# Transformer layer: half-step feed-forward blocks around per-token attention between heads

A Trainium2 kernel in raw Bass, and a series of changes to it. Each change is traced through the code, then its result is given.

The kernel walks 4096 tokens in `TILES` = 8 tiles of 512, and each tile passes through a normalization and feed-forward block, attention between the 16 heads of each token, and a second feed-forward block. Weights and activations are split into float32r high and low halves, so each product of a weight and an activation is three TensorE matmuls that accumulate in the PSUM tensors `acc` and `gu`. ScalarE makes the high halves, Silu, Exp and the sine tables; VectorE makes the low halves, normalization statistics, rotary embedding and attention sums; GpSimd computes the inverse roots and splits the attention weights. The sync queue loads tiles, stores outputs and streams weight slabs through two slots, and `w2t` is Hadamard-transformed on chip before the tile loop. Every order between engines is a counted semaphore, and many dependent VectorE instructions are chained through `s_dve`.

## The inputs

The reference program's inputs, by name, type and shape:

~~~text
L0_attn_x: float32 [4, 1024, 512]
L0_attn_wq: float32 [512, 512]
L0_attn_wk: float32 [512, 512]
L0_attn_wv: float32 [512, 512]
L0_attn_wo: float32 [512, 512]
L0_attn_inv_freq: float32 [16]
L0_ffn_W1: float32 [2048, 512]
L0_ffn_W2: float32 [512, 2048]
L0_ffn_W3: float32 [2048, 512]
~~~

## The kernel

This version passes the check below.

~~~python
from contextlib import ExitStack
import numpy as np
import concourse.bass as bass
from concourse import mybir
FP32 = mybir.dt.float32
FP32R = mybir.dt.float32r
ALU = mybir.AluOpType
ACT = mybir.ActivationFunctionType
AX = mybir.AxisListType
B, S, D, HID = 4, 1024, 512, 2048
HEADS = 16
HD = D // HEADS
NF = HD // 2
P = 128
TOK = 512
TILES = B * S // TOK
SUBS = TOK // P
KT = D // P
HT = HID // P
POS = S // P
EPS = 1e-5
DOWN_SCALE = 0.5 / float(np.sqrt(HID))
SCORE_SCALE = 1.0 / float(np.sqrt(HD))
Q, K, V, O = range(4)
ADDS_TILE = 4
class Count:
    def __init__(self, sem):
        self.sem, self.start, self.k = sem, 0, 0
    def mark(self, ins):
        ins.then_inc(self.sem, 1)
        self.k += 1
        return self.start + self.k
def wide(ap, dim, n):
    shape = list(ap.shape)
    shape[dim] = n
    return ap.broadcast_to(shape)
def build(nc, x, up_raw, w2t, attn_raw, inv_freq, hadamard, identity, out):
    ctx = ExitStack()
    with ctx:
        def sb(name, shape, dt=FP32):
            return ctx.enter_context(nc.sbuf_tensor(name, shape, dt))
        def sem(name):
            return ctx.enter_context(nc.semaphore(name))
        up_pairs = nc.dram_tensor("up_pairs", [HT, P, 2 * 2 * KT * P], FP32).ap()
        down_pairs = nc.dram_tensor("down_pairs", [HT, P, 2 * D], FP32).ap()
        w_attn = sb("w_attn", [P, 4, 2, KT, D], FP32R)
        w_up = sb("w_up", [P, 2, 2, 2, KT, P], FP32R)
        w_down = sb("w_down", [P, 2, 2, D], FP32R)
        xt = [sb(f"xt{i}", [P, 2, KT, TOK], FP32R) for i in range(2)]
        hid = sb("hid", [P, 2, 2, TOK], FP32R)
        gated = sb("gated", [P, 2, TOK])
        x_in = sb("x_in", [P, SUBS, D])
        x_mid = sb("x_mid", [P, SUBS, D])
        x_out = sb("x_out", [P, SUBS, D])
        tok = sb("tok", [P, 4 * SUBS, D])
        prod = sb("prod", [P, 2, 2 * HEADS * HD])
        scores = sb("scores", [P, HEADS, HEADS])
        head_max = sb("head_max", [P, HEADS])
        head_sum = sb("head_sum", [P, HEADS])
        cos_t = sb("cos_t", [P, TILES * SUBS, NF])
        sin_t = sb("sin_t", [P, TILES * SUBS, NF])
        ident = sb("ident", [P, P])
        hada = sb("hada", [P, P])
        freq = sb("freq", [P, NF])
        stats = sb("stats", [P, SUBS, 6])
        mean_var = sb("mean_var", [P, SUBS, 2])
        rstd = sb("rstd", [P, SUBS])
        eps = sb("eps", [P, SUBS])
        mixed = sb("mixed", [P, HEADS, HD])
        carrier = sb("carrier", [P, 64])
        minus_half = sb("minus_half", [P, SUBS])
        acc = ctx.enter_context(nc.psum_tensor("acc", [P, SUBS, TOK], FP32))
        gu = ctx.enter_context(nc.psum_tensor("gu", [P, 4, TOK], FP32))
        s_const = sem("s_const")
        s_w2 = sem("s_w2")
        s_x = sem("s_x")
        s_attn_raw = [sem(f"s_attn_raw{m}") for m in range(4)]
        s_up_raw = [sem(f"s_up_raw{i}") for i in range(2)]
        s_up_loaded = [sem(f"s_up_loaded{i}") for i in range(2)]
        s_down_loaded = [sem(f"s_down_loaded{i}") for i in range(2)]
        s_up_stored = [sem(f"s_up_stored{i}") for i in range(2)]
        s_down_stored = [sem(f"s_down_stored{i}") for i in range(2)]
        s_freq_out = sem("s_freq_out")
        s_tabs = sem("s_tabs")
        s_trig = sem("s_trig")
        s_angle = sem("s_angle")
        s_fwht = sem("s_fwht")
        s_had_ps = sem("s_had_ps")
        s_down_hi = sem("s_down_hi")
        s_down_lo = sem("s_down_lo")
        s_up_hi = sem("s_up_hi")
        s_up_lo = sem("s_up_lo")
        s_wattn = sem("s_wattn")
        s_up_done = sem("s_up_done")
        s_silu = sem("s_silu")
        s_h = sem("s_h")
        s_hid_hi = sem("s_hid_hi")
        s_hid_lo = sem("s_hid_lo")
        s_down_done = sem("s_down_done")
        s_added = sem("s_added")
        s_var = sem("s_var")
        s_eps = sem("s_eps")
        s_rstd = sem("s_rstd")
        s_ln = sem("s_ln")
        s_xt_ps = sem("s_xt_ps")
        s_xt_hi = sem("s_xt_hi")
        s_xt_lo = sem("s_xt_lo")
        s_wo = sem("s_wo")
        s_x2 = sem("s_x2")
        s_mid = sem("s_mid")
        s_qk = sem("s_qk")
        s_rope = sem("s_rope")
        s_v_ps = sem("s_v_ps")
        s_v = sem("s_v")
        s_shift = sem("s_shift")
        s_exp = sem("s_exp")
        s_attn = sem("s_attn")
        s_dve = sem("s_dve")
        s_pool = sem("s_pool")
        block = ctx.enter_context(nc.Block())
        LAST = TILES - 1
        x_v = x.rearrange("(i s p) d -> i p s d", p=P, s=SUBS)
        out_v = out.rearrange("(i s p) d -> i p s d", p=P, s=SUBS)
        @block.sync
        def _(sp):
            def up_slot(u):
                return w_up[:, u].rearrange("p a b c d -> p (a b c d)").bitcast(FP32)
            def down_slot(u):
                return w_down[:, u].rearrange("p a n -> p (a n)").bitcast(FP32)
            def slab(pairs, j):
                return pairs[bass.ds(j, 1)].rearrange("o p n -> p (o n)")
            sp.dma_start(tok[:], w2t.rearrange("a p n -> p a n")).then_inc(s_w2, 16)
            sp.dma_start(hada[:], hadamard).then_inc(s_const, 16)
            sp.dma_start(ident[:], identity).then_inc(s_const, 16)
            sp.dma_start(freq[:], wide(inv_freq.rearrange("(a f) -> a f", a=1), 0, P)).then_inc(s_freq_out, 16)
            sp.dma_start(x_in[:], x_v[0]).then_inc(s_x, 16)
            for j in range(2):
                sp.dma_start(prod[:, j, :], up_raw[j]).then_inc(s_up_raw[j], 16)
            for a in range(HT):
                sp.wait_ge(s_down_hi, a + 1)
                sp.wait_ge(s_down_lo, a + 1)
                sp.dma_start(down_pairs[a], down_slot(a % 2)).then_inc(s_down_stored[a % 2], 16)
            for u in range(2):
                sp.wait_ge(s_down_stored[u], 8 * HT)
            for m in range(4):
                sp.dma_start(tok[:, 4 * m:4 * m + 4, :], attn_raw[m]).then_inc(s_attn_raw[m], 16)
            for j in range(2):
                sp.dma_start(down_slot(j), down_pairs[j]).then_inc(s_down_loaded[j], 16)
            with sp.Fori(0, HT // 2 - 1) as jj:
                for u in range(2):
                    sp.wait_ge(s_up_hi, 2 * jj + u + 1)
                    sp.wait_ge(s_up_lo, 2 * jj + u + 1)
                    sp.dma_start(slab(up_pairs, 2 * jj + u), up_slot(u)).then_inc(s_up_stored[u], 16)
                    sp.dma_start(prod[:, u, :],
                                 slab(up_raw, 2 * jj + u + 2)).then_inc(s_up_raw[u], 16)
                    sp.wait_ge(s_down_done, 2 * jj + u + 1)
                    sp.dma_start(down_slot(u), slab(down_pairs, 2 * jj + u + 2)).then_inc(s_down_loaded[u], 16)
            for u in range(2):
                j = HT - 2 + u
                sp.wait_ge(s_up_hi, j + 1)
                sp.wait_ge(s_up_lo, j + 1)
                sp.dma_start(up_pairs[j], up_slot(u)).then_inc(s_up_stored[u], 16)
            for u in range(2):
                sp.wait_ge(s_up_stored[u], 8 * HT)
            def load_up(j, u):
                sp.dma_start(up_slot(u), slab(up_pairs, j)).then_inc(s_up_loaded[u], 16)
            def load_down(j, u):
                sp.dma_start(down_slot(u), slab(down_pairs, j)).then_inc(s_down_loaded[u], 16)
            def weights(b):
                with sp.Fori(0, HT // 2) as jj:
                    for u in range(2):
                        sp.wait_ge(s_up_done, HT * b + 2 * jj + u - 1)
                        load_up(2 * jj + u, u)
                        sp.wait_ge(s_down_done, HT * b + 2 * jj + u - 1)
                        load_down(2 * jj + u, u)
            sp.wait_ge(s_mid, 1)
            sp.dma_start(x_in[:], x_v[1]).then_inc(s_x, 16)
            def iteration(i, last):
                weights(2 * i - 1)
                if not last:
                    sp.wait_ge(s_mid, i + 1)
                    sp.dma_start(x_in[:].rearrange("p s d -> p s d"),
                                 x_v[bass.ds(i + 1, 1)].rearrange("o p s d -> p (o s) d")).then_inc(s_x, 16)
                weights(2 * i)
                sp.wait_ge(s_added, SUBS * (2 * i + 1))
                sp.dma_start(out_v[bass.ds(i - 1, 1)].rearrange("o p s d -> p (o s) d"), x_out[:]).then_inc(s_freq_out, 16)
            with sp.Fori(1, LAST) as i:
                iteration(i, False)
            iteration(LAST, True)
            weights(2 * TILES - 1)
            sp.wait_ge(s_added, SUBS * 2 * TILES)
            sp.dma_start(out_v[LAST], x_out[:]).then_inc(s_freq_out, 16)
            sp.wait_ge(s_freq_out, 16 * (TILES + 1))
        @block.tensor
        def _(pe):
            def products(o, w_hi, w_lo, m_hi, m_lo, first, last):
                nc.tensor.matmul(o, w_hi, m_hi, start=first, stop=False)
                nc.tensor.matmul(o, w_hi, m_lo, start=False, stop=False)
                return nc.tensor.matmul(o, w_lo, m_hi, start=False, stop=last)
            def up(n, u, X):
                for w in range(2):
                    for k in range(KT):
                        ins = products(gu[:, 2 * u + w, :], w_up[:, u, 0, w, k, :], w_up[:, u, 1, w, k, :],
                                       X[:, 0, k, :], X[:, 1, k, :], k == 0, k == KT - 1)
                ins.then_inc(s_up_done, 1)
            def down(n, u, first, last):
                pe.wait_ge(s_hid_lo, n + 1)
                for s in range(SUBS):
                    ins = products(acc[:, s, :], hid[:, u, 0, s * P:(s + 1) * P], hid[:, u, 1, s * P:(s + 1) * P],
                                   w_down[:, u, 0, :], w_down[:, u, 1, :], first, last)
                ins.then_inc(s_down_done, 1)
            def transposes(src, bank, ks):
                for k in ks:
                    for s in range(SUBS):
                        ins = nc.tensor.transpose(bank[:, k, s * P:(s + 1) * P], tok[:, src(s), k * P:(k + 1) * P], ident[:])
                    ins.then_inc(s_xt_ps, 1)
            def ffn(b, X, build, before_build=None, src=None, first_block=False):
                n0 = HT * b
                def slabs(j, jj, u, kind):
                    if kind == "up":
                        if first_block:
                            pe.wait_ge(s_up_hi, j + 1)
                            pe.wait_ge(s_up_lo, j + 1)
                        else:
                            pe.wait_ge(s_up_loaded[u], 16 * (HT // 2 * (b - 1) + jj + 1))
                    else:
                        pe.wait_ge(s_down_loaded[u], 16 * (HT // 2 * b + jj + 1))
                slabs(0, 0, 0, "up")
                up(n0, 0, X)
                slabs(1, 0, 1, "up")
                up(n0 + 1, 1, X)
                if not first_block:
                    pe.wait_ge(s_added, SUBS * b)
                else:
                    pe.wait_ge(s_down_lo, HT)
                    pe.wait_ge(s_down_hi, HT)
                slabs(0, 0, 0, "down")
                down(n0, 0, True, False)
                with pe.Fori(1, HT // 2) as jj:
                    for u in range(2):
                        slabs(2 * jj + u, jj, u, "up")
                        pe.wait_ge(s_h, n0 + 2 * jj + u - 1)
                        up(n0 + 2 * jj + u, u, X)
                        v = 1 - u
                        slabs(2 * jj + u - 1, jj - v, v, "down")
                        down(n0 + 2 * jj + u - 1, v, False, False)
                if build:
                    before_build()
                    pe.wait_ge(s_h, n0 + HT - 1)
                    transposes(src, gu, (0, 1))
                    pe.wait_ge(s_h, n0 + HT)
                    transposes(src, gu, (2, 3))
                slabs(HT - 1, HT // 2 - 1, 1, "down")
                down(n0 + HT - 1, 1, False, True)
            def project(m, o, X, s):
                for k in range(KT):
                    ins = products(o, X[:, 0, k, s * P:(s + 1) * P], X[:, 1, k, s * P:(s + 1) * P],
                                   w_attn[:, m, 0, k, :], w_attn[:, m, 1, k, :], k == 0, k == KT - 1)
                return ins
            def qkv(i, X, ln, build, first):
                pe.wait_ge(s_xt_lo, 4 * (build + 1))
                for s in range(SUBS):
                    if s < 2:
                        if not first:
                            pe.wait_ge(s_x2, SUBS * (i - 1) + 2 * s + 2)
                    else:
                        pe.wait_ge(s_rope, SUBS * i + s - 1)
                    for m in (Q, K):
                        ins = project(m, gu[:, 2 * (s % 2) + m, :], X, s)
                    ins.then_inc(s_qk, 1)
                    if s == 1 and not first:
                        pe.wait_ge(s_ln, ln + 1)
                        transposes(lambda t: 12 + t, acc, range(KT))
                for s in range(SUBS):
                    pe.wait_ge(s_rope, SUBS * i + s // 2 + 3)
                    project(V, gu[:, s, :], X, s).then_inc(s_v_ps, 1)
            pe.wait_ge(s_const, 32)
            pe.wait_ge(s_fwht, 1)
            for a in range(HT):
                if a >= 4:
                    pe.wait_ge(s_down_hi, a - 3)
                    pe.wait_ge(s_down_lo, a - 3)
                nc.tensor.matmul(acc[:, a % 4, :], hada[:], tok[:, a, :], start=True, stop=True).then_inc(s_had_ps, 1)
            pe.wait_ge(s_ln, 1)
            for k in range(KT):
                for s in range(SUBS):
                    ins = nc.tensor.transpose(gu[:, k, s * P:(s + 1) * P], x_mid[:, s, k * P:(k + 1) * P], ident[:])
                ins.then_inc(s_xt_ps, 1)
            pe.wait_ge(s_xt_lo, 4)
            ffn(0, xt[0], False, first_block=True)
            pe.wait_ge(s_ln, 2)
            transposes(lambda s: 12 + s, acc, range(KT))
            pe.wait_ge(s_wattn, 4)
            qkv(0, xt[0], None, 1, True)
            pe.wait_ge(s_ln, 3)
            pe.wait_ge(s_v, SUBS)
            transposes(lambda s: 12 + s, gu, range(KT))
            def wo(i, build):
                pe.wait_ge(s_xt_lo, 4 * (build + 1))
                for s in range(SUBS):
                    project(O, gu[:, s, :], xt[1], s).then_inc(s_wo, 1)
            def iteration(i, last):
                e, l = 3 + 4 * (i - 1), 3 + 3 * (i - 1)
                pe.wait_ge(s_xt_lo, 4 * e)
                ffn(2 * i - 1, xt[0], True, lambda: pe.wait_ge(s_attn, SUBS * i), lambda s: 2 * s)
                wo(i, e)
                pe.wait_ge(s_ln, l + 1)
                transposes(lambda s: 12 + s, acc, range(KT))
                qkv(i, xt[0], l + 1, e + 1, False)
                pe.wait_ge(s_xt_lo, 4 * (e + 3))
                pe.wait_ge(s_v, SUBS * (i + 1))
                ffn(2 * i, xt[1], not last, lambda: pe.wait_ge(s_ln, l + 3), lambda s: 12 + s)
            with pe.Fori(1, LAST) as i:
                iteration(i, False)
            iteration(LAST, True)
            e, l = 3 + 4 * LAST - 1, 3 + 3 * LAST - 1
            pe.wait_ge(s_attn, SUBS * TILES)
            pe.wait_ge(s_h, HT * (2 * TILES - 1))
            transposes(lambda s: 2 * s, gu, range(KT))
            wo(TILES, e)
            pe.wait_ge(s_ln, l + 1)
            pe.wait_ge(s_added, SUBS * (2 * TILES - 1))
            transposes(lambda s: 12 + s, acc, range(KT))
            pe.wait_ge(s_xt_lo, 4 * (e + 2))
            pe.wait_ge(s_x2, SUBS * TILES)
            ffn(2 * TILES - 1, xt[1], False)
        @block.scalar
        def _(act):
            def silu(n, u, wait):
                act.wait_ge(s_up_done, n + 1)
                if wait:
                    act.wait_ge(s_hid_lo, n - 1)
                nc.scalar.activation(gated[:, u, :], gu[:, 2 * u, :], ACT.Silu).then_inc(s_silu, 1)
            def hid_high(n, u, wait):
                act.wait_ge(s_h, n + 1)
                if wait:
                    act.wait_ge(s_down_done, n - 1)
                nc.scalar.activation(hid[:, u, 0, :], gated[:, u, :], ACT.Copy).then_inc(s_hid_hi, 1)
            def xt_high(X, bank, build):
                for k in range(KT):
                    act.wait_ge(s_xt_ps, 4 * build + k + 1)
                    nc.scalar.activation(X[:, 0, k, :], bank[:, k, :], ACT.Copy).then_inc(s_xt_hi, 1)
            def ffn(b, attention):
                n0 = HT * b
                if attention is None:
                    with act.Fori(0, HT // 2) as jj:
                        for u in range(2):
                            silu(n0 + 2 * jj + u, u, True)
                            hid_high(n0 + 2 * jj + u, u, True)
                else:
                    with act.Fori(0, 2) as h:
                        for j in range(HT // 2):
                            silu(n0 + 8 * h + j, j % 2, True)
                            hid_high(n0 + 8 * h + j, j % 2, True)
                            if j == HT // 4:
                                exp(attention + h)
            def exp(c):
                act.wait_ge(s_shift, c + 1)
                nc.scalar.activation(scores[:], scores[:], ACT.Exp, scale=SCORE_SCALE).then_inc(s_exp, 1)
            act.wait_ge(s_angle, 1)
            nc.scalar.activation(sin_t[:, 0:POS], sin_t[:, 0:POS], ACT.Sin).then_inc(s_trig, 1)
            nc.scalar.activation(cos_t[:, 0:POS], cos_t[:, 0:POS], ACT.Sin).then_inc(s_trig, 1)
            act.wait_ge(s_trig, 2)
            for r in range(1, B):
                nc.scalar.activation(sin_t[:, r * POS:(r + 1) * POS], sin_t[:, 0:POS], ACT.Copy).then_inc(s_trig, 1)
                nc.scalar.activation(cos_t[:, r * POS:(r + 1) * POS], cos_t[:, 0:POS], ACT.Copy).then_inc(s_trig, 1)
            for a in range(HT):
                act.wait_ge(s_had_ps, a + 1)
                if a >= 2:
                    act.wait_ge(s_down_stored[a % 2], 16 * (a // 2))
                nc.scalar.activation(w_down[:, a % 2, 0, :], acc[:, a % 4, :], ACT.Copy, scale=DOWN_SCALE).then_inc(s_down_hi, 1)
            xt_high(xt[0], gu, 0)
            def up_high(n, jj, u, wait):
                act.wait_ge(s_up_raw[u], 16 * (jj + 1))
                if wait:
                    act.wait_ge(s_up_done, n - 1)
                    act.wait_ge(s_up_stored[u], 16 * jj)
                nc.scalar.activation(w_up[:, u, 0].rearrange("p a b c -> p (a b c)"), prod[:, u, :], ACT.Copy).then_inc(s_up_hi, 1)
            up_high(0, 0, 0, False)
            up_high(1, 0, 1, False)
            for u in range(2):
                silu(u, u, False)
                hid_high(u, u, False)
            with act.Fori(1, HT // 2) as jj:
                for u in range(2):
                    up_high(2 * jj + u, jj, u, True)
                    silu(2 * jj + u, u, True)
                    hid_high(2 * jj + u, u, True)
            def move_x(i):
                act.wait_ge(s_added, SUBS * (2 * i) if not isinstance(i, int) or i > 0 else SUBS)
                act.wait_ge(s_ln, 3 + 3 * (i - 1) + 1 if not isinstance(i, int) or i > 0 else 2)
                if not isinstance(i, int) or i > 0:
                    act.wait_ge(s_x2, SUBS * i)
                nc.scalar.activation(x_mid[:], x_in[:], ACT.Copy).then_inc(s_mid, 1)
            def values(i):
                for s in range(SUBS):
                    act.wait_ge(s_v_ps, SUBS * i + s + 1)
                    nc.scalar.activation(tok[:, 8 + s, :], gu[:, s, :], ACT.Copy).then_inc(s_v, 1)
            xt_high(xt[0], acc, 1)
            move_x(0)
            values(0)
            xt_high(xt[0], gu, 2)
            for c in range(2):
                exp(c)
            def iteration(i, last):
                e = 3 + 4 * (i - 1)
                ffn(2 * i - 1, SUBS * (i - 1) + 2)
                xt_high(xt[1], gu, e)
                xt_high(xt[0], acc, e + 1)
                move_x(i)
                xt_high(xt[1], acc, e + 2)
                values(i)
                ffn(2 * i, SUBS * i)
                if not last:
                    xt_high(xt[0], gu, e + 3)
            with act.Fori(1, LAST) as i:
                iteration(i, False)
            iteration(LAST, True)
            for c in (SUBS * TILES - 2, SUBS * TILES - 1):
                exp(c)
            e = 3 + 4 * LAST - 1
            xt_high(xt[1], gu, e)
            xt_high(xt[1], acc, e + 1)
            ffn(2 * TILES - 1, None)
        @block.gpsimd
        def _(pool):
            nc.gpsimd.memset(minus_half[:], -0.5).then_inc(s_tabs, 1)
            nc.gpsimd.memset(eps[:], EPS).then_inc(s_tabs, 1)
            nc.gpsimd.iota(scores[:].rearrange("p a b -> p (a b)")[:, 0:POS], pattern=[[P, POS]], base=0,
                           channel_multiplier=1, allow_small_or_imprecise_dtypes=True).then_inc(s_tabs, 1)
            pool.wait_ge(s_tabs, 3)
            def inverse_root(l):
                pool.wait_ge(s_var, l + 1)
                nc.gpsimd.tensor_tensor(rstd[:], mean_var[:, :, 1], eps[:], ALU.add).then_inc(s_eps, 1)
                pool.wait_ge(s_eps, l + 1)
                nc.gpsimd.tensor_tensor(rstd[:], rstd[:], minus_half[:], ALU.pow).then_inc(s_rstd, 1)
            inverse_root(0)
            for m in range(4):
                pool.wait_ge(s_attn_raw[m], 16)
                raw = tok[:, 4 * m:4 * m + 4, :]
                nc.gpsimd.tensor_copy(w_attn[:, m, 0], raw).then_inc(s_pool, 1)
                pool.wait_ge(s_pool, m + 1)
                nc.gpsimd.tensor_tensor(w_attn[:, m, 1], raw, w_attn[:, m, 0].bitcast(FP32), ALU.subtract).then_inc(s_wattn, 1)
            with pool.Fori(1, 3 + 3 * LAST) as l:
                inverse_root(l)
        @block.vector
        def _(dve):
            chain = Count(s_dve)
            def link(ins):
                dve.wait_ge(s_dve, chain.mark(ins))
            places = iter(range(1, 64))
            def small_copy():
                at = next(places)
                return nc.vector.tensor_copy(carrier[:, at:at + 1], carrier[:, 0:1])
            def carry(sem, value):
                dve.wait_ge(sem, value)
                small_copy()
            def h_and_low(n, u, wait, between, wait_dve=True):
                dve.wait_ge(s_silu, n + 1)
                nc.vector.tensor_tensor(gated[:, u, :], gated[:, u, :], gu[:, 2 * u + 1, :], ALU.mult).then_inc(s_h, 1)
                between()
                dve.wait_ge(s_hid_hi, n + 1)
                nc.vector.tensor_tensor(hid[:, u, 1, :], gated[:, u, :], hid[:, u, 0, :].bitcast(FP32), ALU.subtract)\
                    .then_inc(s_hid_lo, 1)
            def xt_low(X, bank, build):
                for k in range(KT):
                    dve.wait_ge(s_xt_hi, 4 * build + k + 1)
                    nc.vector.tensor_tensor(X[:, 1, k, :], bank[:, k, :], X[:, 0, k, :].bitcast(FP32), ALU.subtract)\
                        .then_inc(s_xt_lo, 1)
            def l_is_later(l):
                return not isinstance(l, int) or l > 0
            def layer_norm(src, dst, l):
                for s in range(SUBS):
                    at = chain.mark(nc.vector.bn_stats(stats[:, s, :], src[:, s, :]))
                carry(s_dve, at)
                if l_is_later(l):
                    carry(s_ln, l)
                for s in range(SUBS):
                    ins = nc.vector.bn_aggr(mean_var[:, s, :], stats[:, s, :])
                ins.then_inc(s_var, 1)
                dve.wait_ge(s_rstd, l + 1)
                for s in range(SUBS):
                    ins = nc.vector.tensor_scalar(dst(s), src[:, s, :], mean_var[:, s, 0:1], rstd[:, s:s + 1],
                                                  ALU.subtract, ALU.mult)
                ins.then_inc(s_ln, 1)
            def add_sums(b, src, dst):
                dve.wait_ge(s_down_done, HT * (b + 1))
                for s in range(SUBS):
                    ins = nc.vector.tensor_tensor(dst[:, s, :], src[:, s, :], acc[:, s, :], ALU.add)
                    ins.then_inc(s_added, 1)
            def heads(ap):
                return ap.rearrange("p (h d) -> p h d", h=HEADS)
            def tok_at(slot):
                if isinstance(slot, int):
                    return heads(tok[:, slot, :])
                return tok[:, bass.ds(slot, 1), :].rearrange("p o (h d) -> p (o h) d", h=HEADS)
            def qk_piece(s, g, half):
                q, k = tok_at(2 * s), tok_at(2 * s + 1)
                o = prod[:, half, :].rearrange("p (h t d) -> p h t d", h=2, t=HEADS)
                return nc.vector.tensor_tensor(
                    o, wide(q[:, 2 * g:2 * g + 2, None, :], 2, HEADS), wide(k[:, None, :, :], 1, 2), ALU.mult)
            def pv_piece(s, g, half):
                v = tok_at(8 + s)
                o = prod[:, half, :].rearrange("p (h d t) -> p h d t", h=2, d=HD)
                return nc.vector.tensor_tensor(
                    o, wide(scores[:, 2 * g:2 * g + 2, None, :], 2, HD),
                    wide(v.rearrange("p t d -> p d t")[:, None, :, :], 1, 2), ALU.mult)
            def qk_sum(g, half):
                return nc.vector.tensor_reduce(scores[:, 2 * g:2 * g + 2, :],
                                               prod[:, half, :].rearrange("p (h t d) -> p h t d", h=2, t=HEADS), AX.X, ALU.add)
            def pv_sum(s, g, half):
                return nc.vector.tensor_reduce(mixed[:, 2 * g:2 * g + 2, :],
                                               prod[:, half, :].rearrange("p (h d t) -> p h d t", h=2, d=HD), AX.X, ALU.add)
            def shift(last_sum, c):
                dve.wait_ge(s_dve, last_sum)
                link(nc.vector.tensor_reduce(head_max[:], scores[:], AX.X, ALU.max))
                nc.vector.tensor_tensor(scores[:], scores[:], wide(head_max[:, :, None], 2, HEADS), ALU.subtract)\
                    .then_inc(s_shift, 1)
            def row_sums(c):
                dve.wait_ge(s_exp, c + 1)
                dve.wait_ge(s_attn, c)
                link(nc.vector.tensor_reduce(head_sum[:], scores[:], AX.X, ALU.add))
                chain.mark(nc.vector.reciprocal(head_sum[:], head_sum[:]))
            PIECES = HEADS // 2
            CHAIN_SUB = 4 * PIECES + 3
            def attention_sub(s, c, step):
                free = [chain.start + chain.k] * 2
                for j in range(HT // 2):
                    g = 2 * (j % 4)
                    at = []
                    piece = qk_piece if j < 4 else pv_piece
                    def first():
                        dve.wait_ge(s_dve, free[0])
                        at.append(chain.mark(piece(s, g, 0)))
                    if j == HT // 4:
                        step(j, lambda: None)
                        row_sums(c)
                        first()
                    else:
                        step(j, first)
                    dve.wait_ge(s_dve, free[1])
                    at.append(chain.mark(piece(s, g + 1, 1)))
                    for half in range(2):
                        dve.wait_ge(s_dve, at[half])
                        done = free[half] = chain.mark(qk_sum(g + half, half) if j < 4 else pv_sum(s, g + half, half))
                    if j == HT // 4 - 1:
                        shift(done, c)
                    if j == HT // 2 - 1:
                        dve.wait_ge(s_dve, done)
                        nc.vector.tensor_tensor(tok_at(2 * s), mixed[:], wide(head_sum[:, :, None], 2, HD),
                                                ALU.mult).then_inc(s_attn, 1)
            def ffn(b, subs, c):
                n0 = HT * b
                if subs is None:
                    with dve.Fori(0, HT // 2) as jj:
                        for u in range(2):
                            h_and_low(n0 + 2 * jj + u, u, True, lambda: None)
                    return
                start = chain.start + chain.k
                with dve.Fori(0, 2) as h:
                    chain.start, chain.k = start + CHAIN_SUB * h, 0
                    attention_sub(h + subs, c + h, lambda j, between: h_and_low(n0 + 8 * h + j, j % 2, True, between))
                    assert chain.k == CHAIN_SUB, chain.k
                chain.start, chain.k = start + 2 * CHAIN_SUB, 0
            def rope(i, s):
                dve.wait_ge(s_qk, SUBS * i + s + 1)
                src = gu[:, 2 * (s % 2):2 * (s % 2) + 2, :].rearrange("p m (h f e) -> p (m h) f e", h=HEADS, e=2)
                x1, x2 = src[:, :, :, 0], src[:, :, :, 1]
                dst = tok[:, 2 * s:2 * s + 2, :].rearrange("p m (h e f) -> p (m h) e f", h=HEADS, e=2)
                def table(t):
                    if isinstance(i, int):
                        a = t[:, SUBS * i + s:SUBS * i + s + 1, :]
                    else:
                        a = t[:, bass.ds(SUBS * i + s, 1), :]
                    return wide(a, 1, 2 * HEADS)
                def tmp(r, part):
                    return prod[:, r, :].rearrange("p (e h f) -> p e h f", e=2, h=2 * HEADS)[:, part]
                dve.wait_ge(s_dve, chain.start + chain.k)
                at = []
                for r, part, a, t in ((0, 0, x1, cos_t), (0, 1, x2, sin_t), (1, 0, x1, sin_t), (1, 1, x2, cos_t)):
                    ins = nc.vector.tensor_tensor(tmp(r, part), a, table(t), ALU.mult)
                    at.append(chain.mark(ins))
                dve.wait_ge(s_dve, at[1])
                nc.vector.tensor_tensor(dst[:, :, 0, :], tmp(0, 0), tmp(0, 1), ALU.subtract)
                dve.wait_ge(s_dve, at[3])
                link(nc.vector.tensor_tensor(dst[:, :, 1, :], tmp(1, 0), tmp(1, 1), ALU.add))
                small_copy().then_inc(s_rope, 1)
            link(nc.vector.memset(carrier[:, 0:1], 0.0))
            dve.wait_ge(s_x, 16)
            layer_norm(x_in, lambda s: x_mid[:, s, :], 0)
            dve.wait_ge(s_freq_out, 16)
            dve.wait_ge(s_tabs, 3)
            pos = scores[:].rearrange("p a b -> p (a b)")[:, 0:POS]
            angle = gated[:, 0, 0:POS * NF].rearrange("p (a b) -> p a b", a=POS)
            turns = gated[:, 1, 0:POS * NF].rearrange("p (a b) -> p a b", a=POS)
            link(nc.vector.tensor_tensor(angle, wide(pos[:, :, None], 2, NF), wide(freq[:, None, :], 1, POS), ALU.mult))
            MAGIC = 1.5 * 2.0 ** 23
            TWO_PI = 2.0 * np.pi
            C1 = 6.28125
            C2 = float(np.float32(np.round((TWO_PI - C1) * 2.0 ** 21) / 2.0 ** 21))
            C3 = float(np.float32(TWO_PI - C1 - C2))
            LIMIT = float(np.float32(3.1415925))
            for table, quarter in ((sin_t, 0.0), (cos_t, 0.25)):
                r = table[:, 0:POS]
                link(nc.vector.tensor_scalar(turns, angle, float(1.0 / TWO_PI), quarter, ALU.mult, ALU.add))
                link(nc.vector.tensor_scalar(turns, turns, MAGIC, None, ALU.add))
                link(nc.vector.tensor_scalar(turns, turns, MAGIC, None, ALU.subtract))
                link(nc.vector.scalar_tensor_tensor(r, turns, -C1, angle, ALU.mult, ALU.add))
                link(nc.vector.scalar_tensor_tensor(r, turns, -C2, r, ALU.mult, ALU.add))
                link(nc.vector.scalar_tensor_tensor(r, turns, -C3, r, ALU.mult, ALU.add))
                if quarter:
                    link(nc.vector.tensor_scalar(r, r, float(np.pi / 2), None, ALU.add))
                link(nc.vector.tensor_scalar(r, r, LIMIT, -LIMIT, ALU.min, ALU.max))
            small_copy().then_inc(s_angle, 1)
            dve.wait_ge(s_w2, 16)
            for st in (1, 2, 4, 8):
                v = tok[:].rearrange("p (g e t) n -> p g e (t n)", e=2, t=st)
                a, b = v[:, :, 0, :], v[:, :, 1, :]
                link(nc.vector.tensor_tensor(b, a, b, ALU.subtract))
                link(nc.vector.scalar_tensor_tensor(a, a, 2.0, b, ALU.mult, ALU.subtract))
            small_copy().then_inc(s_fwht, 1)
            for a in range(HT):
                dve.wait_ge(s_down_hi, a + 1)
                nc.vector.scalar_tensor_tensor(w_down[:, a % 2, 1, :], acc[:, a % 4, :], DOWN_SCALE,
                                               w_down[:, a % 2, 0, :].bitcast(FP32), ALU.mult, ALU.subtract).then_inc(s_down_lo, 1)
            xt_low(xt[0], gu, 0)
            def up_low(n, u):
                dve.wait_ge(s_up_hi, n + 1)
                nc.vector.tensor_tensor(w_up[:, u, 1].rearrange("p a b c -> p (a b c)"), prod[:, u, :],
                                        w_up[:, u, 0].rearrange("p a b c -> p (a b c)").bitcast(FP32), ALU.subtract).then_inc(s_up_lo, 1)
            up_low(0, 0)
            up_low(1, 1)
            for u in range(2):
                h_and_low(u, u, False, lambda: None)
            with dve.Fori(1, HT // 2) as jj:
                for u in range(2):
                    up_low(2 * jj + u, u)
                    h_and_low(2 * jj + u, u, True, lambda: None)
            normed = lambda s: tok[:, 12 + s, :]
            dve.wait_ge(s_wattn, 4)
            add_sums(0, x_in, x_in)
            dve.wait_ge(s_added, SUBS)
            layer_norm(x_in, normed, 1)
            xt_low(xt[0], acc, 1)
            dve.wait_ge(s_trig, 2 * B)
            for s in range(SUBS):
                rope(0, s)
            dve.wait_ge(s_x, 32)
            layer_norm(x_in, normed, 2)
            xt_low(xt[0], gu, 2)
            dve.wait_ge(s_v, SUBS)
            for s in range(2):
                attention_sub(s, s, lambda j, between: between())
            def after_attention(i, l):
                dve.wait_ge(s_mid, i)
                for s in range(SUBS):
                    dve.wait_ge(s_wo, SUBS * (i - 1) + s + 1)
                    nc.vector.tensor_tensor(x_out[:, s, :], x_mid[:, s, :], gu[:, s, :], ALU.add).then_inc(s_x2, 1)
                dve.wait_ge(s_x2, SUBS * i)
                layer_norm(x_out, normed, l)
            def iteration(i, last):
                e, l = 3 + 4 * (i - 1), 3 + 3 * (i - 1)
                ffn(2 * i - 1, 2, SUBS * (i - 1) + 2)
                xt_low(xt[1], gu, e)
                add_sums(2 * i - 1, x_in, x_in)
                dve.wait_ge(s_added, SUBS * 2 * i)
                layer_norm(x_in, normed, l)
                xt_low(xt[0], acc, e + 1)
                dve.wait_ge(s_freq_out, 16 * i)
                after_attention(i, l + 1)
                rope(i, 0)
                rope(i, 1)
                xt_low(xt[1], acc, e + 2)
                rope(i, 2)
                rope(i, 3)
                if not last:
                    dve.wait_ge(s_x, 16 * (i + 2))
                    layer_norm(x_in, normed, l + 2)
                carry(s_v, SUBS * (i + 1))
                ffn(2 * i, 0, SUBS * i)
                if not last:
                    xt_low(xt[0], gu, e + 3)
                add_sums(2 * i, x_out, x_out)
            start = chain.start + chain.k
            PER = 3 * SUBS + 4 * CHAIN_SUB + 5 * SUBS
            with dve.Fori(1, LAST) as i:
                chain.start, chain.k = start + PER * (i - 1), 0
                iteration(i, False)
            chain.start, chain.k = start + PER * (LAST - 1), 0
            iteration(LAST, True)
            for s in range(2, SUBS):
                attention_sub(s, SUBS * LAST + s, lambda j, between: between())
            e, l = 3 + 4 * LAST - 1, 3 + 3 * LAST - 1
            xt_low(xt[1], gu, e)
            dve.wait_ge(s_freq_out, 16 * TILES)
            after_attention(TILES, l)
            xt_low(xt[1], acc, e + 1)
            ffn(2 * TILES - 1, None, None)
            add_sums(2 * TILES - 1, x_out, x_out)
def hadamard_128():
    h = np.ones((1, 1), np.float32)
    while h.shape[0] < P:
        h = np.block([[h, h], [h, -h]]).astype(np.float32)
    return h
def kernel(L0_attn_x, L0_attn_wq, L0_attn_wk, L0_attn_wv, L0_attn_wo, L0_attn_inv_freq, L0_ffn_W1, L0_ffn_W2, L0_ffn_W3):
    import concourse.bacc as bacc
    from concourse.bass_utils import run_bass_kernel_spmd
    def contraction_major(w, n):
        return np.asarray(w).reshape(-1, n, KT, P).transpose(0, 3, 2, 1)
    w1, w3 = contraction_major(L0_ffn_W1, P), contraction_major(L0_ffn_W3, P)
    arrays = {
        "x": np.asarray(L0_attn_x).reshape(B * S, D),
        "up_raw": np.stack([w1, w3], axis=2).reshape(HT, P, 2 * KT * P),
        "w2t": np.asarray(L0_ffn_W2).T.reshape(HT, P, D),
        "attn_raw": np.stack([contraction_major(w, D)[0] for w in (L0_attn_wq, L0_attn_wk, L0_attn_wv, L0_attn_wo)]),
        "inv_freq": np.asarray(L0_attn_inv_freq),
        "hadamard": hadamard_128(),
        "identity": np.eye(P, dtype=np.float32),
    }
    arrays = {name: np.ascontiguousarray(a) for name, a in arrays.items()}
    nc = bacc.Bacc("TRN2", target_bir_lowering=False, num_devices=1)
    aps = [nc.dram_tensor(name, a.shape, FP32, kind="ExternalInput").ap() for name, a in arrays.items()]
    out = nc.dram_tensor("out", (B * S, D), FP32, kind="ExternalOutput").ap()
    build(nc, *aps, out)
    r = run_bass_kernel_spmd(nc, [arrays], core_ids=[0])
    return r.results[0]["out"].reshape(B, S, D)
~~~

## The check

Each version is built for the chip and then run in the instruction-level simulator with its race detector on. The run must end, and the outputs must be finite and agree with the reference within bounds. A version can fail by a data race (a PSUM bank conflict among them), a semaphore race, a deadlock, NaN or inf, wrong values, a read of memory that it has not written, or a refusal by the build. The simulator fills memory that was never written with NaN and refuses most reads of bytes that still belong to an earlier tile.

## Change 1, to the kernel above

~~~diff
--- before.py
+++ after.py
@@ -80,7 +80,7 @@
         s_down_loaded = [sem(f"s_down_loaded{i}") for i in range(2)]
         s_up_stored = [sem(f"s_up_stored{i}") for i in range(2)]
         s_down_stored = [sem(f"s_down_stored{i}") for i in range(2)]
-        s_freq_out = sem("s_freq_out")
+        s_out_stored = sem("s_out_stored")
         s_tabs = sem("s_tabs")
         s_trig = sem("s_trig")
         s_angle = sem("s_angle")
@@ -132,7 +132,7 @@
             sp.dma_start(tok[:], w2t.rearrange("a p n -> p a n")).then_inc(s_w2, 16)
             sp.dma_start(hada[:], hadamard).then_inc(s_const, 16)
             sp.dma_start(ident[:], identity).then_inc(s_const, 16)
-            sp.dma_start(freq[:], wide(inv_freq.rearrange("(a f) -> a f", a=1), 0, P)).then_inc(s_freq_out, 16)
+            sp.dma_start(freq[:], wide(inv_freq.rearrange("(a f) -> a f", a=1), 0, P)).then_inc(s_const, 16)
             sp.dma_start(x_in[:], x_v[0]).then_inc(s_x, 16)
             for j in range(2):
                 sp.dma_start(prod[:, j, :], up_raw[j]).then_inc(s_up_raw[j], 16)
@@ -183,14 +183,14 @@
                                  x_v[bass.ds(i + 1, 1)].rearrange("o p s d -> p (o s) d")).then_inc(s_x, 16)
                 weights(2 * i)
                 sp.wait_ge(s_added, SUBS * (2 * i + 1))
-                sp.dma_start(out_v[bass.ds(i - 1, 1)].rearrange("o p s d -> p (o s) d"), x_out[:]).then_inc(s_freq_out, 16)
+                sp.dma_start(out_v[bass.ds(i - 1, 1)].rearrange("o p s d -> p (o s) d"), x_out[:]).then_inc(s_out_stored, 16)
             with sp.Fori(1, LAST) as i:
                 iteration(i, False)
             iteration(LAST, True)
             weights(2 * TILES - 1)
             sp.wait_ge(s_added, SUBS * 2 * TILES)
-            sp.dma_start(out_v[LAST], x_out[:]).then_inc(s_freq_out, 16)
-            sp.wait_ge(s_freq_out, 16 * (TILES + 1))
+            sp.dma_start(out_v[LAST], x_out[:]).then_inc(s_out_stored, 16)
+            sp.wait_ge(s_out_stored, 16 * TILES)
         @block.tensor
         def _(pe):
             def products(o, w_hi, w_lo, m_hi, m_lo, first, last):
@@ -274,7 +274,7 @@
                 for s in range(SUBS):
                     pe.wait_ge(s_rope, SUBS * i + s // 2 + 3)
                     project(V, gu[:, s, :], X, s).then_inc(s_v_ps, 1)
-            pe.wait_ge(s_const, 32)
+            pe.wait_ge(s_const, 48)
             pe.wait_ge(s_fwht, 1)
             for a in range(HT):
                 if a >= 4:
@@ -584,12 +584,13 @@
                 nc.vector.tensor_tensor(dst[:, :, 0, :], tmp(0, 0), tmp(0, 1), ALU.subtract)
                 dve.wait_ge(s_dve, at[3])
                 link(nc.vector.tensor_tensor(dst[:, :, 1, :], tmp(1, 0), tmp(1, 1), ALU.add))
-                small_copy().then_inc(s_rope, 1)
-            link(nc.vector.memset(carrier[:, 0:1], 0.0))
+                nc.vector.tensor_copy(head_max[:, 0:1], head_sum[:, 0:1]).then_inc(s_rope, 1)
+            nc.vector.memset(head_sum[:], 0.0).then_inc(s_dve, 1)
+            chain.k += 1
             dve.wait_ge(s_x, 16)
             layer_norm(x_in, lambda s: x_mid[:, s, :], 0)
-            dve.wait_ge(s_freq_out, 16)
-            dve.wait_ge(s_tabs, 3)
+            dve.wait_ge(s_const, 48)
+            dve.wait_ge(s_tabs, 2)
             pos = scores[:].rearrange("p a b -> p (a b)")[:, 0:POS]
             angle = gated[:, 0, 0:POS * NF].rearrange("p (a b) -> p a b", a=POS)
             turns = gated[:, 1, 0:POS * NF].rearrange("p (a b) -> p a b", a=POS)
@@ -611,14 +612,14 @@
                 if quarter:
                     link(nc.vector.tensor_scalar(r, r, float(np.pi / 2), None, ALU.add))
                 link(nc.vector.tensor_scalar(r, r, LIMIT, -LIMIT, ALU.min, ALU.max))
-            small_copy().then_inc(s_angle, 1)
+            nc.vector.tensor_copy(head_max[:, 0:1], head_sum[:, 0:1]).then_inc(s_angle, 1)
             dve.wait_ge(s_w2, 16)
             for st in (1, 2, 4, 8):
                 v = tok[:].rearrange("p (g e t) n -> p g e (t n)", e=2, t=st)
                 a, b = v[:, :, 0, :], v[:, :, 1, :]
                 link(nc.vector.tensor_tensor(b, a, b, ALU.subtract))
                 link(nc.vector.scalar_tensor_tensor(a, a, 2.0, b, ALU.mult, ALU.subtract))
-            small_copy().then_inc(s_fwht, 1)
+            nc.vector.tensor_copy(head_max[:, 0:1], head_sum[:, 0:1]).then_inc(s_fwht, 1)
             for a in range(HT):
                 dve.wait_ge(s_down_hi, a + 1)
                 nc.vector.scalar_tensor_tensor(w_down[:, a % 2, 1, :], acc[:, a % 4, :], DOWN_SCALE,
@@ -652,7 +653,8 @@
             for s in range(2):
                 attention_sub(s, s, lambda j, between: between())
             def after_attention(i, l):
-                dve.wait_ge(s_mid, i)
+                if not (isinstance(i, int) and i == 0):
+                    dve.wait_ge(s_mid, i)
                 for s in range(SUBS):
                     dve.wait_ge(s_wo, SUBS * (i - 1) + s + 1)
                     nc.vector.tensor_tensor(x_out[:, s, :], x_mid[:, s, :], gu[:, s, :], ALU.add).then_inc(s_x2, 1)
@@ -666,7 +668,7 @@
                 dve.wait_ge(s_added, SUBS * 2 * i)
                 layer_norm(x_in, normed, l)
                 xt_low(xt[0], acc, e + 1)
-                dve.wait_ge(s_freq_out, 16 * i)
+                dve.wait_ge(s_out_stored, 16 * (i - 1))
                 after_attention(i, l + 1)
                 rope(i, 0)
                 rope(i, 1)
@@ -676,7 +678,7 @@
                 if not last:
                     dve.wait_ge(s_x, 16 * (i + 2))
                     layer_norm(x_in, normed, l + 2)
-                carry(s_v, SUBS * (i + 1))
+                dve.wait_ge(s_v, SUBS * (i + 1))
                 ffn(2 * i, 0, SUBS * i)
                 if not last:
                     xt_low(xt[0], gu, e + 3)
@@ -692,7 +694,7 @@
                 attention_sub(s, SUBS * LAST + s, lambda j, between: between())
             e, l = 3 + 4 * LAST - 1, 3 + 3 * LAST - 1
             xt_low(xt[1], gu, e)
-            dve.wait_ge(s_freq_out, 16 * TILES)
+            dve.wait_ge(s_out_stored, 16 * LAST)
             after_attention(TILES, l)
             xt_low(xt[1], acc, e + 1)
             ffn(2 * TILES - 1, None, None)
~~~

The change moves the `freq` load onto `s_const`, renames the output semaphore, replaces several small copies with `head_sum`-to-`head_max` copies, clears `head_sum` instead of `carrier`, and lowers the `s_tabs` wait. Two things are to be checked: whether `s_tabs` at 2 guarantees that the iota into `scores` has finished, and whether `carrier[:, 0:1]` is written before `carry` reads it through `small_copy`.

Three GpSimd instructions raise `s_tabs` by 1 each: the memset of `minus_half`, the memset of `eps` and the iota into `scores`. The two memsets alone bring it to 2, so the lowered wait by itself does not cover the iota. `pos` is a view of those columns of `scores`, and the multiply into `angle` reads it next. But the first `layer_norm` stands before that wait and itself waits for `s_rstd` at 1, which GpSimd raises only in `inverse_root(0)`, behind `pool.wait_ge(s_tabs, 3)`. The iota has therefore finished before `pos` is read.

The kernel's one memset of `carrier[:, 0:1]` is gone, replaced by `nc.vector.memset(head_sum[:], 0.0)`. `small_copy` still reads `carrier[:, 0:1]`, and `carry` still calls it. In `layer_norm(x_in, lambda s: x_mid[:, s, :], 0)` four `bn_stats` raise `s_dve` from 1 to 5, `carry(s_dve, at)` waits for 5, and the copy then reads column 0, which nothing has written.

That call stands before the `s_tabs` wait, so it is met first. A chip would not be harmed by this read, since the copied value only reaches other `carrier` columns, which nothing reads.

Verdict: it reads memory that it has not written, or goes out of bounds.

Result: the version read memory that it had not written, or went out of bounds.

~~~text
RuntimeError: Attempt to read data for sbuf tensor carrier (id: 31) accessed memory that's uninitialized
~~~

## Change 2, to the kernel above

~~~diff
--- before.py
+++ after.py
@@ -67,7 +67,7 @@
         rstd = sb("rstd", [P, SUBS])
         eps = sb("eps", [P, SUBS])
         mixed = sb("mixed", [P, HEADS, HD])
-        carrier = sb("carrier", [P, 64])
+        carrier = sb("carrier", [P, 2])
         minus_half = sb("minus_half", [P, SUBS])
         acc = ctx.enter_context(nc.psum_tensor("acc", [P, SUBS, TOK], FP32))
         gu = ctx.enter_context(nc.psum_tensor("gu", [P, 4, TOK], FP32))
@@ -80,7 +80,7 @@
         s_down_loaded = [sem(f"s_down_loaded{i}") for i in range(2)]
         s_up_stored = [sem(f"s_up_stored{i}") for i in range(2)]
         s_down_stored = [sem(f"s_down_stored{i}") for i in range(2)]
-        s_freq_out = sem("s_freq_out")
+        s_out_stored = sem("s_out_stored")
         s_tabs = sem("s_tabs")
         s_trig = sem("s_trig")
         s_angle = sem("s_angle")
@@ -132,7 +132,7 @@
             sp.dma_start(tok[:], w2t.rearrange("a p n -> p a n")).then_inc(s_w2, 16)
             sp.dma_start(hada[:], hadamard).then_inc(s_const, 16)
             sp.dma_start(ident[:], identity).then_inc(s_const, 16)
-            sp.dma_start(freq[:], wide(inv_freq.rearrange("(a f) -> a f", a=1), 0, P)).then_inc(s_freq_out, 16)
+            sp.dma_start(freq[:], wide(inv_freq.rearrange("(a f) -> a f", a=1), 0, P)).then_inc(s_const, 16)
             sp.dma_start(x_in[:], x_v[0]).then_inc(s_x, 16)
             for j in range(2):
                 sp.dma_start(prod[:, j, :], up_raw[j]).then_inc(s_up_raw[j], 16)
@@ -183,14 +183,14 @@
                                  x_v[bass.ds(i + 1, 1)].rearrange("o p s d -> p (o s) d")).then_inc(s_x, 16)
                 weights(2 * i)
                 sp.wait_ge(s_added, SUBS * (2 * i + 1))
-                sp.dma_start(out_v[bass.ds(i - 1, 1)].rearrange("o p s d -> p (o s) d"), x_out[:]).then_inc(s_freq_out, 16)
+                sp.dma_start(out_v[bass.ds(i - 1, 1)].rearrange("o p s d -> p (o s) d"), x_out[:]).then_inc(s_out_stored, 16)
             with sp.Fori(1, LAST) as i:
                 iteration(i, False)
             iteration(LAST, True)
             weights(2 * TILES - 1)
             sp.wait_ge(s_added, SUBS * 2 * TILES)
-            sp.dma_start(out_v[LAST], x_out[:]).then_inc(s_freq_out, 16)
-            sp.wait_ge(s_freq_out, 16 * (TILES + 1))
+            sp.dma_start(out_v[LAST], x_out[:]).then_inc(s_out_stored, 16)
+            sp.wait_ge(s_out_stored, 16 * TILES)
         @block.tensor
         def _(pe):
             def products(o, w_hi, w_lo, m_hi, m_lo, first, last):
@@ -274,7 +274,7 @@
                 for s in range(SUBS):
                     pe.wait_ge(s_rope, SUBS * i + s // 2 + 3)
                     project(V, gu[:, s, :], X, s).then_inc(s_v_ps, 1)
-            pe.wait_ge(s_const, 32)
+            pe.wait_ge(s_const, 48)
             pe.wait_ge(s_fwht, 1)
             for a in range(HT):
                 if a >= 4:
@@ -448,13 +448,9 @@
             chain = Count(s_dve)
             def link(ins):
                 dve.wait_ge(s_dve, chain.mark(ins))
-            places = iter(range(1, 64))
-            def small_copy():
-                at = next(places)
-                return nc.vector.tensor_copy(carrier[:, at:at + 1], carrier[:, 0:1])
             def carry(sem, value):
                 dve.wait_ge(sem, value)
-                small_copy()
+                nc.vector.tensor_copy(carrier[:, 1:2], carrier[:, 0:1])
             def h_and_low(n, u, wait, between, wait_dve=True):
                 dve.wait_ge(s_silu, n + 1)
                 nc.vector.tensor_tensor(gated[:, u, :], gated[:, u, :], gu[:, 2 * u + 1, :], ALU.mult).then_inc(s_h, 1)
@@ -584,11 +580,11 @@
                 nc.vector.tensor_tensor(dst[:, :, 0, :], tmp(0, 0), tmp(0, 1), ALU.subtract)
                 dve.wait_ge(s_dve, at[3])
                 link(nc.vector.tensor_tensor(dst[:, :, 1, :], tmp(1, 0), tmp(1, 1), ALU.add))
-                small_copy().then_inc(s_rope, 1)
-            link(nc.vector.memset(carrier[:, 0:1], 0.0))
+                nc.vector.tensor_copy(carrier[:, 1:2], carrier[:, 0:1]).then_inc(s_rope, 1)
+            link(nc.vector.memset(carrier[:], 0.0))
             dve.wait_ge(s_x, 16)
             layer_norm(x_in, lambda s: x_mid[:, s, :], 0)
-            dve.wait_ge(s_freq_out, 16)
+            dve.wait_ge(s_const, 48)
             dve.wait_ge(s_tabs, 3)
             pos = scores[:].rearrange("p a b -> p (a b)")[:, 0:POS]
             angle = gated[:, 0, 0:POS * NF].rearrange("p (a b) -> p a b", a=POS)
@@ -611,14 +607,14 @@
                 if quarter:
                     link(nc.vector.tensor_scalar(r, r, float(np.pi / 2), None, ALU.add))
                 link(nc.vector.tensor_scalar(r, r, LIMIT, -LIMIT, ALU.min, ALU.max))
-            small_copy().then_inc(s_angle, 1)
+            nc.vector.tensor_copy(carrier[:, 1:2], carrier[:, 0:1]).then_inc(s_angle, 1)
             dve.wait_ge(s_w2, 16)
             for st in (1, 2, 4, 8):
                 v = tok[:].rearrange("p (g e t) n -> p g e (t n)", e=2, t=st)
                 a, b = v[:, :, 0, :], v[:, :, 1, :]
                 link(nc.vector.tensor_tensor(b, a, b, ALU.subtract))
                 link(nc.vector.scalar_tensor_tensor(a, a, 2.0, b, ALU.mult, ALU.subtract))
-            small_copy().then_inc(s_fwht, 1)
+            nc.vector.tensor_copy(carrier[:, 1:2], carrier[:, 0:1]).then_inc(s_fwht, 1)
             for a in range(HT):
                 dve.wait_ge(s_down_hi, a + 1)
                 nc.vector.scalar_tensor_tensor(w_down[:, a % 2, 1, :], acc[:, a % 4, :], DOWN_SCALE,
@@ -652,7 +648,8 @@
             for s in range(2):
                 attention_sub(s, s, lambda j, between: between())
             def after_attention(i, l):
-                dve.wait_ge(s_mid, i)
+                if not (isinstance(i, int) and i == 0):
+                    dve.wait_ge(s_mid, i)
                 for s in range(SUBS):
                     dve.wait_ge(s_wo, SUBS * (i - 1) + s + 1)
                     nc.vector.tensor_tensor(x_out[:, s, :], x_mid[:, s, :], gu[:, s, :], ALU.add).then_inc(s_x2, 1)
@@ -666,7 +663,7 @@
                 dve.wait_ge(s_added, SUBS * 2 * i)
                 layer_norm(x_in, normed, l)
                 xt_low(xt[0], acc, e + 1)
-                dve.wait_ge(s_freq_out, 16 * i)
+                dve.wait_ge(s_out_stored, 16 * (i - 1))
                 after_attention(i, l + 1)
                 rope(i, 0)
                 rope(i, 1)
@@ -692,7 +689,7 @@
                 attention_sub(s, SUBS * LAST + s, lambda j, between: between())
             e, l = 3 + 4 * LAST - 1, 3 + 3 * LAST - 1
             xt_low(xt[1], gu, e)
-            dve.wait_ge(s_freq_out, 16 * TILES)
+            dve.wait_ge(s_out_stored, 16 * LAST)
             after_attention(TILES, l)
             xt_low(xt[1], acc, e + 1)
             ffn(2 * TILES - 1, None, None)
~~~

The change shrinks `carrier` to two columns, aims every small copy at `carrier[:, 1:2]`, counts the `freq` load on `s_const`, and gives output stores their own semaphore `s_out_stored`. Two things are to be checked: whether successive writes of `carrier[:, 1:2]` are ordered against one another, and whether the `s_out_stored` thresholds cover the store of `x_out` that precedes each overwrite in `after_attention`.

`layer_norm` ends its four `bn_stats` with `carry(s_dve, at)`, which now copies into `carrier[:, 1:2]`. This copy raises no semaphore. For `l` = 0 no second carry follows, and the linked instructions between it and the `s_angle` copy order those two writes.

For `l` = 1, `l_is_later(l)` holds and `carry(s_ln, l)` follows at once. Its wait is for the single `s_ln` increment that the last `tensor_scalar` of the first normalization raised long before, so it says nothing about the copy just issued. The second copy writes the same column with no wait on the first between the two: an unsynchronized write after write on `carrier`. A chip would not be harmed, because both copies write the 0.0 of column 0 and nothing reads column 1.

Stores of `x_out` raise `s_out_stored` by 16 each. Before `after_attention` in iteration `i`, at most `i - 1` stores can have been issued and the wait is `16 * (i - 1)`; the tail waits `16 * LAST` = 112 for seven. That place holds.

Verdict: it fails with a data race.

Result: the version failed with a data race.

~~~text
RaceCondition: Single-core race (core 0)
WRITE(carrier) without proper synchronization with prior op WRITE(carrier) which is DVE instruction #117, but this WRITE is only synchronized with DVE instructions through #116.
Prior Instruction I-3411 : DVE TensorCopy wait:S[s_dve]>=33 out=[dt.float32@carrier_set+1:[[2, 128], [1, 1]]] in=[dt.float32@carrier_set:[[2, 128], [1, 1]]] 
Current Instruction I-3413 : DVE TensorCopy wait:S[s_ln]>=1 out=[dt.float32@carrier_set+1:[[2, 128], [1, 1]]] in=[dt.float32@carrier_set:[[2, 128], [1, 1]]] 
~~~

## Change 3, to the kernel above

This one passes the check and is taken as given; a later change starts from it.

~~~diff
--- before.py
+++ after.py
@@ -652,7 +652,8 @@
             for s in range(2):
                 attention_sub(s, s, lambda j, between: between())
             def after_attention(i, l):
-                dve.wait_ge(s_mid, i)
+                if not (isinstance(i, int) and i == 0):
+                    dve.wait_ge(s_mid, i)
                 for s in range(SUBS):
                     dve.wait_ge(s_wo, SUBS * (i - 1) + s + 1)
                     nc.vector.tensor_tensor(x_out[:, s, :], x_mid[:, s, :], gu[:, s, :], ALU.add).then_inc(s_x2, 1)
~~~

## Change 4, to the kernel above

~~~diff
--- before.py
+++ after.py
@@ -611,14 +611,14 @@
                 if quarter:
                     link(nc.vector.tensor_scalar(r, r, float(np.pi / 2), None, ALU.add))
                 link(nc.vector.tensor_scalar(r, r, LIMIT, -LIMIT, ALU.min, ALU.max))
-            small_copy().then_inc(s_angle, 1)
+            nc.vector.tensor_copy(carrier[:, 1:2], carrier[:, 0:1]).then_inc(s_angle, 1)
             dve.wait_ge(s_w2, 16)
             for st in (1, 2, 4, 8):
                 v = tok[:].rearrange("p (g e t) n -> p g e (t n)", e=2, t=st)
                 a, b = v[:, :, 0, :], v[:, :, 1, :]
                 link(nc.vector.tensor_tensor(b, a, b, ALU.subtract))
                 link(nc.vector.scalar_tensor_tensor(a, a, 2.0, b, ALU.mult, ALU.subtract))
-            small_copy().then_inc(s_fwht, 1)
+            nc.vector.tensor_copy(carrier[:, 1:2], carrier[:, 0:1]).then_inc(s_fwht, 1)
             for a in range(HT):
                 dve.wait_ge(s_down_hi, a + 1)
                 nc.vector.scalar_tensor_tensor(w_down[:, a % 2, 1, :], acc[:, a % 4, :], DOWN_SCALE,
~~~

The change replaces the `small_copy` calls that signal `s_angle` and `s_fwht` with copies into the fixed column `carrier[:, 1:2]`. Two things are to be checked: whether `s_angle` and `s_fwht` are still raised only after the table and `tok` writes they announce, and whether both writes of `carrier[:, 1:2]` are ordered after the first `layer_norm`'s `carry` write there and against each other.

The memset of `carrier[:, 0:1]` brings `s_dve` to 1, the first normalization to 5, the `angle` multiply to 6, the sine table's seven links to 13 and the cosine table's eight to 21. `link` places its wait after each instruction, so the `s_angle` copy stands behind `s_dve` at 21 and both tables are written before ScalarE starts `ACT.Sin`. The transform adds four passes of two links, reaching 29, and its last wait stands before the `s_fwht` copy. TensorE reads `tok` only after that.

Column 1 is the first that `places` hands out, so the normalization's `carry` writes it too. Between that write and the `s_angle` copy stand linked instructions 6 to 21; between the `s_angle` and `s_fwht` copies stand 22 to 29. The Trainium skill (PSUM — Partial Sum Buffer) calls VectorE's queue strict FIFO and says that attached increments fire on completion, so each waited link lies behind the earlier copy. Later `small_copy` calls take columns from 2 on, so the three writes of column 1 are ordered and have no other rival.

Verdict: it passes the check.

Result: the version passed the check.

## Change 5, on top of change 3

~~~diff
--- before.py
+++ after.py
@@ -80,7 +80,7 @@
         s_down_loaded = [sem(f"s_down_loaded{i}") for i in range(2)]
         s_up_stored = [sem(f"s_up_stored{i}") for i in range(2)]
         s_down_stored = [sem(f"s_down_stored{i}") for i in range(2)]
-        s_freq_out = sem("s_freq_out")
+        s_out_stored = sem("s_out_stored")
         s_tabs = sem("s_tabs")
         s_trig = sem("s_trig")
         s_angle = sem("s_angle")
@@ -132,7 +132,7 @@
             sp.dma_start(tok[:], w2t.rearrange("a p n -> p a n")).then_inc(s_w2, 16)
             sp.dma_start(hada[:], hadamard).then_inc(s_const, 16)
             sp.dma_start(ident[:], identity).then_inc(s_const, 16)
-            sp.dma_start(freq[:], wide(inv_freq.rearrange("(a f) -> a f", a=1), 0, P)).then_inc(s_freq_out, 16)
+            sp.dma_start(freq[:], wide(inv_freq.rearrange("(a f) -> a f", a=1), 0, P)).then_inc(s_const, 16)
             sp.dma_start(x_in[:], x_v[0]).then_inc(s_x, 16)
             for j in range(2):
                 sp.dma_start(prod[:, j, :], up_raw[j]).then_inc(s_up_raw[j], 16)
@@ -183,14 +183,14 @@
                                  x_v[bass.ds(i + 1, 1)].rearrange("o p s d -> p (o s) d")).then_inc(s_x, 16)
                 weights(2 * i)
                 sp.wait_ge(s_added, SUBS * (2 * i + 1))
-                sp.dma_start(out_v[bass.ds(i - 1, 1)].rearrange("o p s d -> p (o s) d"), x_out[:]).then_inc(s_freq_out, 16)
+                sp.dma_start(out_v[bass.ds(i - 1, 1)].rearrange("o p s d -> p (o s) d"), x_out[:]).then_inc(s_out_stored, 16)
             with sp.Fori(1, LAST) as i:
                 iteration(i, False)
             iteration(LAST, True)
             weights(2 * TILES - 1)
             sp.wait_ge(s_added, SUBS * 2 * TILES)
-            sp.dma_start(out_v[LAST], x_out[:]).then_inc(s_freq_out, 16)
-            sp.wait_ge(s_freq_out, 16 * (TILES + 1))
+            sp.dma_start(out_v[LAST], x_out[:]).then_inc(s_out_stored, 16)
+            sp.wait_ge(s_out_stored, 16 * TILES)
         @block.tensor
         def _(pe):
             def products(o, w_hi, w_lo, m_hi, m_lo, first, last):
@@ -274,7 +274,7 @@
                 for s in range(SUBS):
                     pe.wait_ge(s_rope, SUBS * i + s // 2 + 3)
                     project(V, gu[:, s, :], X, s).then_inc(s_v_ps, 1)
-            pe.wait_ge(s_const, 32)
+            pe.wait_ge(s_const, 48)
             pe.wait_ge(s_fwht, 1)
             for a in range(HT):
                 if a >= 4:
@@ -467,14 +467,10 @@
                     dve.wait_ge(s_xt_hi, 4 * build + k + 1)
                     nc.vector.tensor_tensor(X[:, 1, k, :], bank[:, k, :], X[:, 0, k, :].bitcast(FP32), ALU.subtract)\
                         .then_inc(s_xt_lo, 1)
-            def l_is_later(l):
-                return not isinstance(l, int) or l > 0
             def layer_norm(src, dst, l):
                 for s in range(SUBS):
                     at = chain.mark(nc.vector.bn_stats(stats[:, s, :], src[:, s, :]))
                 carry(s_dve, at)
-                if l_is_later(l):
-                    carry(s_ln, l)
                 for s in range(SUBS):
                     ins = nc.vector.bn_aggr(mean_var[:, s, :], stats[:, s, :])
                 ins.then_inc(s_var, 1)
@@ -588,7 +584,7 @@
             link(nc.vector.memset(carrier[:, 0:1], 0.0))
             dve.wait_ge(s_x, 16)
             layer_norm(x_in, lambda s: x_mid[:, s, :], 0)
-            dve.wait_ge(s_freq_out, 16)
+            dve.wait_ge(s_const, 48)
             dve.wait_ge(s_tabs, 3)
             pos = scores[:].rearrange("p a b -> p (a b)")[:, 0:POS]
             angle = gated[:, 0, 0:POS * NF].rearrange("p (a b) -> p a b", a=POS)
@@ -667,7 +663,7 @@
                 dve.wait_ge(s_added, SUBS * 2 * i)
                 layer_norm(x_in, normed, l)
                 xt_low(xt[0], acc, e + 1)
-                dve.wait_ge(s_freq_out, 16 * i)
+                dve.wait_ge(s_out_stored, 16 * (i - 1))
                 after_attention(i, l + 1)
                 rope(i, 0)
                 rope(i, 1)
@@ -693,7 +689,7 @@
                 attention_sub(s, SUBS * LAST + s, lambda j, between: between())
             e, l = 3 + 4 * LAST - 1, 3 + 3 * LAST - 1
             xt_low(xt[1], gu, e)
-            dve.wait_ge(s_freq_out, 16 * TILES)
+            dve.wait_ge(s_out_stored, 16 * LAST)
             after_attention(TILES, l)
             xt_low(xt[1], acc, e + 1)
             ffn(2 * TILES - 1, None, None)
~~~

The change removes the `s_ln` carry from `layer_norm`, moves the `freq` load onto `s_const`, and counts output stores alone on `s_out_stored`. Two things are to be checked: whether each `bn_aggr` write of `mean_var` and later `rstd` update is ordered after the previous normalization's reads, and whether the `s_out_stored` thresholds cover the store of `x_out` before `after_attention` overwrites it.

The previous normalization's `tensor_scalar` instructions read `mean_var` and `rstd` on VectorE. Four `bn_stats` follow on the same queue, and `carry(s_dve, at)` waits for the last of them before any `bn_aggr` writes `mean_var`. The Trainium skill (VectorE: DVE Perf Modes) says that a semaphore or one intervening instruction removes even a same-engine read-after-write hazard; for this write after read, four instructions and a wait on the last of them stand between. GpSimd's earlier read of `mean_var` ended before `s_rstd` let those `tensor_scalar` run, and its next write of `rstd` waits for `s_var` from the new `bn_aggr`. The removed carry marked nothing on `s_dve`, so `PER` stays 172.

Iteration `i` makes one store, after `s_added` reaches `SUBS * (2 * i + 1)`. When `after_attention` overwrites `x_out` in that iteration, `i - 1` stores precede it and the wait is `16 * (i - 1)`, which is 0 for the first. The tail waits 112 for seven stores, and the sync queue waits 128 for eight. `s_const` collects three loads of 16, and both its waits ask for 48.

Verdict: it passes the check.

Result: the version passed the check.
